# A change to a kernel

A Trainium2 kernel in raw Bass. Each change is traced through the code before it is run; then its result is given, and at the end why.

## The inputs

From the reference program:

~~~python
kernel_name = 'mk_adaln_attn_ffn_d1_seqx_r8_0d362e'
~~~

The reference program's inputs, by name, type and shape:

~~~text
x: float32 [32, 128, 128]
cond_64: float32 [32, 64]
fside_16xSxS_0: float32 [16, 128, 128]
mask_BxS_bk0: bool [32, 128]
L0_cond_wt: float32 [8, 128]
L0_cond_wg: float32 [8, 64]
L0_cond_w_gate: float32 [8, 128, 64]
L0_cond_w_up: float32 [8, 128, 64]
L0_cond_w_down: float32 [8, 64, 128]
L0_cond_sw_gate: float32 [128, 128]
L0_cond_sw_up: float32 [128, 128]
L0_cond_sw_down: float32 [128, 128]
L0_attn_ln_g: float32 [128]
L0_attn_ln_b: float32 [128]
L0_attn_in_proj_w: float32 [512, 128]
L0_attn_conv_w: float32 [256, 1, 4]
L0_attn_conv_b: float32 [256]
L0_attn_x_proj_w: float32 [40, 256]
L0_attn_dt_proj_w: float32 [256, 8]
L0_attn_dt_proj_b: float32 [256]
L0_attn_A_log: float32 [256, 16]
L0_attn_D: float32 [256]
L0_attn_out_proj_w: float32 [128, 256]
L0_cond2_g_in: float32 [128]
L0_cond2_null_attn_bias: float32 [16]
L0_cond2_Wq: float32 [128, 1024]
L0_cond2_Wkv: float32 [128, 128]
L0_cond2_Wo: float32 [1024, 128]
L0_cond2_g_out: float32 [128]
L0_ffn_router_W: float32 [128, 15]
L0_ffn_router_b: float32 [15]
L0_ffn_sW1: float32 [128, 128]
L0_ffn_sb1: float32 [128]
L0_ffn_sW2: float32 [128, 128]
L0_ffn_sb2: float32 [128]
L0_ffn_eW1: float32 [15, 128, 128]
L0_ffn_eb1: float32 [15, 128]
L0_ffn_eW2: float32 [15, 128, 128]
L0_ffn_eb2: float32 [15, 128]
~~~

## The kernel

This version passes the check below. Parts that the changes do not touch are left out, as marked.

~~~python
from contextlib import ExitStack
import concourse.bass as bass
from concourse import mybir
ALU = mybir.AluOpType
ACT = mybir.ActivationFunctionType
AX = mybir.AxisListType
F32 = mybir.dt.float32
BF16 = mybir.dt.bfloat16
U8 = mybir.dt.uint8
P = 128
GB = 4
T = GB * P
EPS = 1e-5
NEG = -1.0e30
TAPS = 4
NS = 16
NH, DH = 16, 64
EA, KA = 8, 2
ED, KD = 15, 3
DTR = 8
LEAK = 0.01
CLAMP = 30.0
WORK = 5
SENT = -1.0
def head_at(pos):
    quad, j = divmod(pos, 4)
    return 8 * (quad // 2) + 2 * j + quad % 2
class Steps:
    def __init__(self, sem, names):
        self.sem, self.names, self.no, self.next = sem, names, {n: i for i, n in enumerate(names)}, 0
        assert len(self.no) == len(names)
    def done(self, name):
        assert self.names[self.next] == name, (self.names[self.next], name)
        self.next = (self.next + 1) % len(self.names)
        return self.sem, 1
    def at(self, name, g=0):
        return self.sem, g * len(self.names) + self.no[name] + 1
class WorkBanks:
    def __init__(self, uses, before=()):
        n = len(uses)
        assert len(set(uses)) == n and n >= WORK
        self.last = uses[-WORK:]
        self.bank = {u: (i - n) % WORK for i, u in enumerate(uses)}
        self.prev = {}
        holder = {i: (u, True) for i, u in enumerate(before)}
        for u in uses:
            self.prev[u] = holder.get(self.bank[u])
            holder[self.bank[u]] = (u, False)
SHIFT = {"mix": 3, "pre": 2, "scan": 2, "att": 1, "ffn": 0}
STAGES = ("mix", "pre", "scan", "att", "ffn")
SLOTS = [
    [("ffn", "acc-1"), ("ffn", "e0"), ("att", "q3"), ("att", "q4"), ("mix", "router")],
    [("ffn", "e1"), ("att", "q5"), ("att", "q6"), ("mix", "cwA")],
    [("ffn", "e2"), ("att", "q7"), ("att", "k"), ("att", "v")],
    [("ffn", "e3"), ("att", "S0")],
    [("ffn", "e4"), ("att", "S1"), ("att", "P0")],
    [("ffn", "e5"), ("att", "T0"), ("mix", "m0"), ("att", "V0")],
    [("ffn", "e6"), ("att", "S2"), ("att", "O0"), ("att", "P1")],
    [("ffn", "e7"), ("att", "T1"), ("att", "W0"), ("att", "V1")],
    [("ffn", "e8"), ("att", "S3"), ("att", "O1"), ("att", "P2")],
    [("ffn", "e9"), ("att", "T2"), ("att", "W1"), ("mix", "m1"), ("att", "V2")],
    [("ffn", "e10"), ("att", "P3"), ("att", "O2"), ("mix", "m2"), ("att", "W2")],
    [("ffn", "e11"), ("att", "T3"), ("mix", "m3"), ("att", "V3")],
    [("ffn", "e12"), ("att", "O3"), ("att", "W3")],
    [("ffn", "e13"), ("ffn", "e14")],
    [("ffn", "acc14"), ("mix", "m4"), ("ffn", "fin")],
    [("mix", "moe"), ("mix", "norm")],
]
assert len(SLOTS) == NS
SCHEDULE = [
    ("pre", "u0"), ("pre", "u1"), ("ffn", "keep"), ("ffn", "norm"), ("att", "op"), ("pre", "xy"), ("att", "norm"),
    ("pre", "su0"), ("pre", "su1"), ("pre", "r0"), ("pre", "r1"), ("ffn", "xfT"), ("pre", "bc"), ("att", "xn2T"),
    ("ffn", "lgD"), ("pre", "d"), ("att", "q0"), ("ffn", "router"), ("pre", "sp"), ("mix", "xT"), ("mix", "lgA"),
    ("att", "q1"), ("att", "q2"), ("ffn", "cwD"), ("ffn", "z15"), ("scan", "start"),
    *[item for s, others in enumerate(SLOTS) for item in [("scan", s), *others]],
    ("scan", "end"), ("mix", "xnT"),
]
PV_HEADS = [(0, 6), (6, 11), (11, 16)]
FFN_EXPERTS = [f"e{e}" for e in range(ED)]
def router_steps(k):
    return (["mx", "ls"] + [f"top{b}" for b in range(GB)] + ["cut"] + [f"rest{b}" for b in range(GB)]
            + ["sel", "z"] + (["d", "ds"] if k == KA else []) + ["ri", "cw", "hi", "r", "mid", "lo"])
NORM_V = [f"{w}{b}" for w in ("st", "mv", "xn") for b in range(GB)]
NORM_A = ["lnv", "rstd"]
PE_STEPS = {
    "mix": {"xT": ["xT"], "lgA": ["lgA"], "cwA": ["cwA"], **{f"m{k}": [f"gate{k}", f"up{k}", f"wide{k}"] for k in range(4)},
            "m4": ["gate4", "up4"], "moe": ["moe"], "xnT": ["xnT"]},
    "pre": {"u0": ["u0"], "u1": ["u1"], "r0": ["r0"], "r1": ["r1"], "bc": ["bc"], "d": ["d0", "d1"]},
    "scan": {"start": ["b0"], **{s: [f"c{s}"] + ([f"b{s + 1}"] if s + 1 < NS else []) for s in range(NS)}},
    "att": {"op": ["op"], "xn2T": ["xn2T"], **{f"q{k}": [f"q{k}"] for k in range(8)}, "k": ["k"], "v": ["v"],
            **{f"S{b}": [f"s{i}_{b}" for i in range(4)] for b in range(GB)},
            **{f"T{b}": [f"t{i}_{b}" for i in range(4)] for b in range(GB)},
            **{f"V{b}": [f"pv{i}_{b}" for i in range(3)] for b in range(GB)},
            **{f"O{b}": [f"o{i}_{b}" for i in range(2)] for b in range(GB)},
            **{f"W{b}": [f"wo_{b}"] for b in range(GB)}},
# ... lines 96 to 98 left out
}
ACT_STEPS = {
    "mix": {"xT": ["xT"], "router": ["exp"], "cwA": ["cw3"], **{f"m{k}": [f"gate{k}"] for k in range(5)}, "moe": ["y"],
            "norm": NORM_A, "xnT": ["xnT"]},
    "pre": {"su0": ["u0"], "su1": ["u1"], "r0": ["r0"], "r1": ["r1"], "bc": ["bc_hi", "dt", "bc_mid"],
            "sp": ["e0", "sp0", "e1", "sp1"]},
    "scan": {"start": ["decay0"], **{s: [f"decay{s + 1}"] for s in range(NS - 1)}},
    "att": {"norm": NORM_A, "xn2T": ["xnT"], **{f"q{k}": [f"q{k}"] for k in range(8)}, "k": ["k"], "v": ["v", "null"],
            **{f"P{b}": [f"p_{b}", f"pn_{b}"] for b in range(GB)},
            **{f"T{b}": [f"t{i}_{b}" for i in range(4)] for b in range(GB)},
            **{f"O{b}": [f"o{i}_{b}" for i in range(2)] for b in range(GB)},
            **{f"W{b}": [f"wo_{b}"] for b in range(GB)}},
    "ffn": {"keep": ["keep"], "norm": NORM_A, "xfT": ["xfT"], "router": ["exp"], "cwD": ["cw3"], "z15": ["h15"],
            **{f"e{e}": [f"h{e}"] for e in range(ED)}, "fin": ["ff"]},
}
DVE_STEPS = {
    "mix": {"lgA": ["lg"], "router": router_steps(KA), **{f"m{k}": [f"lk{k}", f"gu{k}", f"h{k}"] for k in range(4)}, "m4": ["lk4", "h4"],
            "norm": NORM_V},
    "pre": {"bc": ["bc_r", "bc_lo"], "d": ["cl0", "cl1"], "sp": ["de0", "de1", "du"]},
    "scan": {"start": ["drive0"], **{s: [f"state{s}"] + ([f"drive{s + 1}"] if s + 1 < NS else []) + [f"read{s}"]
                                     for s in range(NS)}, "end": ["yd0", "yd1", "yg"]},
    "att": {"op": ["x2"], "norm": NORM_V, "v": ["mask"],
            **{f"S{b}": [f"s{i}_{b}" for i in range(4)] + [f"mx_{b}", f"mn_{b}"] for b in range(GB)},
            **{f"V{b}": [f"{v}{i}_{b}" for i in range(3) for v in ("den", "rden", "on")] for b in range(GB)}},
    "ffn": {"norm": NORM_V, "lgD": ["lg"], "router": router_steps(KD), **{f"e{e}": [f"c{e}"] for e in range(ED)}, "fin": ["out"]},
}
POOL_STEPS = {
    "pre": {"xy": ["xy"]},
    "scan": {s: [f"y{s}"] for s in range(1, NS)},
    "att": {f"S{b}": [f"null_{b}", f"sub_{b}"] for b in range(GB)},
}
SETUP_USES = ["s_conv0", "s_conv1", "s_res", "s_out", "s_xp", "s_dt", "s_small", "s_cond", "s_crow"]
def first(g):
    return isinstance(g, int) and g == 0
def in_order(table, stage):
    return [step for st, item in SCHEDULE if st == stage for step in table[stage].get(item, [])]
def body_uses(stages):
    return [(st, u) for st, item in SCHEDULE if st in stages and st != "scan"
            for u in PE_STEPS[st].get(item, []) if not u.startswith("acc")]
def mixture_block_kernel(nc, A, out):
    x, cond_64, fside, mask = A["x"], A["cond_64"], A["fside_16xSxS_0"], A["mask_BxS_bk0"]
    NB = x.shape[0]
    NG = NB // GB
    assert x.shape[1] == P and x.shape[2] == P and NB % GB == 0
    with ExitStack() as ctx:
        def sb(name, shape, dt=F32):
            return ctx.enter_context(nc.sbuf_tensor(name, shape, dt))
        def sem(name):
            return ctx.enter_context(nc.semaphore(name))
        work = [ctx.enter_context(nc.psum_tensor(f"work{i}", [P, 512], F32)) for i in range(WORK)]
        b_wide = ctx.enter_context(nc.psum_tensor("b_wide", [P, 512], F32))
        c_wide = ctx.enter_context(nc.psum_tensor("c_wide", [P, 512], F32))
        ffn_sum = ctx.enter_context(nc.psum_tensor("ffn_sum", [P, 512], F32))
# ... lines 152 to 180 left out
        conv_b, dt_b, d_skip = cols[:, 0:2], cols[:, 2:4], cols[:, 4:6]
# ... lines 182 to 202 left out
        stats = {st: sb(f"stats_{st}", [P, GB, 6]) for st in ("mix", "att", "ffn")}
        mv = {st: sb(f"mv_{st}", [P, GB, 2]) for st in ("mix", "att", "ffn")}
        rstd = {st: sb(f"rstd_{st}", [P, GB]) for st in ("mix", "att", "ffn")}
        xn_n = {st: sb(f"xn_n_{st}", [P, GB, P]) for st in ("mix", "att", "ffn")}
# ... lines 207 to 209 left out
        mx = {st: sb(f"mx_{st}", [P, GB]) for st in both}
        zs = {st: sb(f"zs_{st}", [P, GB]) for st in both}
        ds_ = sb("ds_", [P, GB])
        pr = {"mix": sb("pr_mix", [P, GB, 16]), "ffn": sb("pr_ffn", [P, GB, 24])}
# ... lines 214 to 218 left out
        cw3_t = {"mix": sb("cw3_t_mix", [3 * EA, T], BF16), "ffn": sb("cw3_t_ffn", [3 * ED, T], BF16)}
# ... lines 220 to 222 left out
        xy = sb("xy", [P, GB, P])
        xn_t = sb("xn_t", [P, GB, TAPS - 1 + P])
        u_c = sb("u_c", [P, 2, T])
        res_s = sb("res_s", [P, 2, T])
# ... lines 227 to 231 left out
        decay = sb("decay", [P, 2, 2 * T])
        chain = sb("chain", [P, 3, 2 * T])
        y_sum = sb("y_sum", [P, 2 * T])
# ... lines 235 to 242 left out
        sc = sb("sc", [P, 2, NH, P])
        smax = sb("smax", [P, 2, NH])
# ... lines 245 to 276 left out
        pe_mix, pe_pre, pe_scan, pe_att, pe_ffn = (pe_s[st] for st in STAGES)
        act_mix, act_pre, act_scan, act_att, act_ffn = (act_s[st] for st in STAGES)
        dve_mix, dve_pre, dve_scan, dve_att, dve_ffn = (dve_s[st] for st in STAGES)
        pool_pre, pool_scan, pool_att = (pool_s[st] for st in ("pre", "scan", "att"))
# ... lines 281 to 300 left out
        def stages_of(i):
            return tuple(st for st in STAGES if 0 <= i + SHIFT[st] < NG)
        LOOP = (1, NG - 3)
        assert all(stages_of(i) == STAGES for i in range(*LOOP))
        banks_of = {}
        before = [("set", u) for u in set_banks.last]
# ... lines 307 to 311 left out
        def run_bodies(eng, body):
            for i in range(-3, LOOP[0]):
                body(i, banks_of[i], stages_of(i))
            with eng.Fori(*LOOP) as i:
                body(i, banks_of[LOOP[0]], STAGES)
            for i in range(LOOP[1], NG):
                body(i, banks_of[i], stages_of(i))
        block = ctx.enter_context(nc.Block())
        def row(ap):
            return ap.rearrange("(a n) -> a n", a=1)
# ... lines 322 to 372 left out
        ALL_LOADED = 16 * len(loads)
        CONSTS = 14
# ... lines 375 to 400 left out
        def _(pool):
            pool.memset(ident[:], 0.0).then_inc(consts, 1)
            for t, v in ((ones_row, 1.0), (ones_bf, 1.0), (eps_col, EPS), (pr["mix"], SENT), (pr["ffn"], SENT),
                         (xn_t, 0.0), (cw3["mix"], 0.0), (cw3["ffn"], 0.0), (v_a, 1.0), (decay, 0.0)):
                pool.memset(t[:], v).then_inc(consts, 1)
            pool.memset(dtw_n[:, :, 0:96], 0.0).then_inc(consts, 1)
            pool.wait_ge(consts, 1)
            pool.affine_select(out=ident[:], in_=ident[:], compare_op=ALU.not_equal, fill=1.0, base=0,
                               pattern=[[-1, P]], channel_multiplier=1).then_inc(consts, 1)
            pool.wait_ge(loaded, ALL_LOADED)
            pool.affine_select(out=bias[:], in_=bias[:], compare_op=ALU.is_ge, fill=NEG, base=0,
                               pattern=[[0, NH], [-1, P]], channel_multiplier=1).then_inc(consts, 1)
            def body(i, banks, stages):
                for stage, item in SCHEDULE:
# ... lines 415 to 417 left out
                    if item == "xy":
                        if not first(g):
                            pool.wait_ge(*dve_att.at("x2", g - 1))
                        pool.wait_ge(*act_mix.at("y", g))
                        pool.wait_ge(x_loaded, 16 * (g + 1))
                        pool.tensor_tensor(xy[:], x_n[:], y_n[:], ALU.add).then_inc(*pool_pre.done("xy"))
                    elif stage == "scan":
                        s = item
                        if s == 1:
                            if not first(g):
                                pool.wait_ge(*dve_scan.at("yd1", g - 1))
                            pool.wait_ge(*dve_scan.at("read1", g))
                            pool.tensor_tensor(y_sum[:], chain[:, 0, :], chain[:, 1, :],
                                               ALU.add).then_inc(*pool_scan.done("y1"))
                        else:
                            pool.wait_ge(*pool_scan.at(f"y{s - 1}", g))
                            pool.wait_ge(*dve_scan.at(f"read{s}", g))
                            pool.tensor_tensor(y_sum[:], y_sum[:], chain[:, s % 3, :],
                                               ALU.add).then_inc(*pool_scan.done(f"y{s}"))
                    else:
                        b = int(item[1:])
                        s = b % 2
                        pool.wait_ge(*dve_att.at(f"mn_{b}", g))
                        pool.tensor_tensor(p_null[:, s, :], s_null[:, b, :], smax[:, s, :],
                                           ALU.subtract).then_inc(*pool_att.done(f"null_{b}"))
# ... lines 443 to 446 left out
        def _(act):
# ... lines 448 to 475 left out
            def normalise(stage, g):
                dve, mine = dve_s[stage], act_s[stage]
                act.wait_ge(*dve.at(f"mv{GB - 1}", g))
                act.activation(rstd[stage][:], mv[stage][:, :, 1], ACT.Ln, bias=eps_col[:]).then_inc(*mine.done("lnv"))
                act.wait_ge(*mine.at("lnv", g))
                act.activation(rstd[stage][:], rstd[stage][:], ACT.Exp, scale=-0.5).then_inc(*mine.done("rstd"))
            def weights_t(stage, use, n, src, g):
                act.wait_ge(*pe_s[stage].at(use, g))
                act.activation(cw3_t[stage][:], src[:].bitcast(BF16)[0:n, 0:T], copy).then_inc(*act_s[stage].done("cw3"))
            def mix(item, g, out_of):
# ... lines 486 to 501 left out
                elif item == "moe":
                    act.wait_ge(*pe_mix.at("moe", g))
                    if not first(g):
                        act.wait_ge(*pool_pre.at("xy", g - 1))
                    act.activation(y_n[:].rearrange("p b d -> p (b d)"), out_of("moe")[:],
                                   copy).then_inc(*act_mix.done("y"))
                elif item == "norm":
                    normalise("mix", g)
                elif item == "xnT":
                    act.wait_ge(*pe_mix.at("xnT", g))
                    act.activation(xn_t[:, :, TAPS - 1:], out_of("xnT")[:].rearrange("p (b s) -> p b s", b=GB),
                                   ACT.Identity, scale=ln_g, bias=ln_b).then_inc(*act_mix.done("xnT"))
            def pre(item, g, out_of):
                if item in ("su0", "su1"):
                    h = int(item[2:])
                    act.wait_ge(*pe_pre.at(f"u{h}", g))
                    act.activation(u_c[:, h, :], out_of(f"u{h}")[:], ACT.Silu,
                                   bias=conv_b[:, h:h + 1]).then_inc(*act_pre.done(f"u{h}"))
                elif item in ("r0", "r1"):
                    h = int(item[1:])
                    act.wait_ge(*pe_pre.at(f"r{h}", g))
                    act.activation(res_s[:, h, :], out_of(f"r{h}")[:], ACT.Silu).then_inc(*act_pre.done(f"r{h}"))
                    if h == 1:
                        act.preload_act_table_set("natural_log_exp_and_others")
                elif item == "bc":
                    act.wait_ge(*pe_pre.at("bc", g))
                    act.activation(bc3[:], out_of("bc")[0:96, :], copy).then_inc(*act_pre.done("bc_hi"))
                    act.activation(dt_s, out_of("bc")[96:104, :], copy).then_inc(*act_pre.done("dt"))
                    act.wait_ge(*dve_pre.at("bc_r", g))
                    act.activation(bc3[0:64, :], bc_r, copy).then_inc(*act_pre.done("bc_mid"))
                elif item == "sp":
                    for h in range(2):
                        act.wait_ge(*dve_pre.at(f"cl{h}", g))
                        act.activation(delta[:, h, :], delta[:, h, :], ACT.Exp).then_inc(*act_pre.done(f"e{h}"))
                        act.wait_ge(*act_pre.at(f"e{h}", g))
                        act.activation(delta[:, h, :], delta[:, h, :], ACT.Ln, bias=1.0).then_inc(*act_pre.done(f"sp{h}"))
            def scan(item, g, out_of):
                if item == "end" or item == NS - 1:
                    return
                s = 0 if item == "start" else item + 1
                if s == 0:
                    act.wait_ge(*dve_pre.at("de1", g))
                if s >= 2:
                    act.wait_ge(*dve_scan.at(f"state{s - 2}", g))
                elif not first(g):
                    act.wait_ge(*dve_scan.at(f"state{NS - 2 + s}", g - 1))
                for h in range(2):
                    view = decay[:, s % 2, h * T:(h + 1) * T].rearrange("p (b l) -> p b l", b=GB)
                    ins = act.activation(view[:, :, 1:], delta[:, h, :].rearrange("p (b l) -> p b l", b=GB)[:, :, 1:],
                                         ACT.Exp, scale=a_neg[:, h, s:s + 1])
                ins.then_inc(*act_scan.done(f"decay{s}"))
            def att(item, g, out_of):
                if item == "norm":
                    normalise("att", g)
                elif item == "xn2T":
                    act.wait_ge(*pe_att.at("xn2T", g))
                    act.activation(x2n_t[:], out_of("xn2T")[:], copy, scale=g_in).then_inc(*act_att.done("xnT"))
                elif item[0] == "q":
                    k = int(item[1:])
                    act.wait_ge(*pe_att.at(f"q{k}", g))
                    act.activation(q_t[:, k, :], out_of(f"q{k}")[:], copy,
                                   scale=DH ** -0.5).then_inc(*act_att.done(f"q{k}"))
                elif item == "k":
                    act.wait_ge(*pe_att.at("k", g))
                    act.activation(k_t[:], out_of("k")[:], copy).then_inc(*act_att.done("k"))
                elif item == "v":
                    act.wait_ge(*pe_att.at("v", g))
                    vn = out_of("v")[:, 0:GB * (DH + NH)].rearrange("p (b n) -> p b n", b=GB)
                    act.activation(v_a[:, :, 0:DH], vn[:, :, 0:DH], copy).then_inc(*act_att.done("v"))
                    act.activation(s_null[:], vn[:, :, DH:], copy).then_inc(*act_att.done("null"))
                elif item[0] == "P":
                    b = int(item[1:])
                    s = b % 2
                    act.wait_ge(*pool_att.at(f"sub_{b}", g))
                    act.activation(sc[:, s], sc[:, s], ACT.Exp).then_inc(*act_att.done(f"p_{b}"))
                    act.activation(p_null[:, s, :], p_null[:, s, :], ACT.Exp).then_inc(*act_att.done(f"pn_{b}"))
                elif item[0] == "T":
                    b = int(item[1:])
                    for i in range(4):
                        act.wait_ge(*pe_att.at(f"t{i}_{b}", g))
                        act.activation(p_t[:, 4 * i:4 * i + 4, :].rearrange("p h i -> p (h i)"),
                                       out_of(f"t{i}_{b}")[:], copy).then_inc(*act_att.done(f"t{i}_{b}"))
                elif item[0] == "O":
                    b = int(item[1:])
                    for i in range(2):
                        act.wait_ge(*pe_att.at(f"o{i}_{b}", g))
                        act.activation(o_t[:, 4 * i:4 * i + 4, :].rearrange("p k i -> p (k i)"),
                                       out_of(f"o{i}_{b}")[:], copy).then_inc(*act_att.done(f"o{i}_{b}"))
                elif item[0] == "W":
                    b = int(item[1:])
                    act.wait_ge(*pe_att.at(f"wo_{b}", g))
                    act.activation(a_n[:, b, :], out_of(f"wo_{b}")[:, 0:P], copy).then_inc(*act_att.done(f"wo_{b}"))
# ... lines 594 to 625 left out
            def body(i, banks, stages):
                for stage, item in SCHEDULE:
                    if stage in stages:
                        todo[stage](item, i + SHIFT[stage], lambda use: work[banks.bank[(stage, use)]])
            run_bodies(act, body)
        @block.vector
        def _(dve):
# ... lines 633 to 664 left out
            def normalise(stage, src, g, gaps):
                mine, others = dve_s[stage], act_s[stage]
                for b in range(GB):
                    dve.bn_stats(stats[stage][:, b, :], src[:, b, :]).then_inc(*mine.done(f"st{b}"))
                dve.wait_ge(*mine.at(f"st{GB - 1}", g))
                dve.memset(gap[:, gaps:gaps + 1], 0.0)
                for b in range(GB):
                    dve.bn_aggr(mv[stage][:, b, :], stats[stage][:, b, :]).then_inc(*mine.done(f"mv{b}"))
                dve.wait_ge(*others.at("rstd", g))
                for b in range(GB):
                    dve.tensor_scalar(xn_n[stage][:, b, :], src[:, b, :], mv[stage][:, b, 0:1], rstd[stage][:, b:b + 1],
                                      ALU.subtract, ALU.mult).then_inc(*mine.done(f"xn{b}"))
# ... lines 677 to 682 left out
                dve.tensor_reduce(mx_[:], lg_[:, :, 0:E], AX.X, ALU.max).then_inc(*mine.done("mx"))
# ... lines 684 to 722 left out
                    dve.tensor_tensor(lg["mix"][:, :, 0:EA], out_of("lgA")[:, 0:GB * EA].rearrange("p (b e) -> p b e", b=GB),
                                      cond_logits[:, bass.ds(g * GB, GB), :], ALU.add).then_inc(*dve_mix.done("lg"))
# ... lines 725 to 745 left out
            def pre(item, g, out_of):
                if item == "bc":
                    dve.wait_ge(*act_pre.at("dt", g))
                    dve.tensor_tensor(bc_r, out_of("bc")[0:64, :], bc3[0:64, :],
                                      ALU.subtract).then_inc(*dve_pre.done("bc_r"))
                    dve.wait_ge(*act_pre.at("bc_mid", g))
                    dve.tensor_tensor(bc3[0:32, :], bc_dt[0:32, :], bc3[0:32, :],
                                      ALU.subtract).then_inc(*dve_pre.done("bc_lo"))
                elif item == "d":
                    for h in range(2):
                        dve.wait_ge(*pe_pre.at(f"d{h}", g))
                        dve.tensor_scalar(delta[:, h, :], out_of(f"d{h}")[:], dt_b[:, h:h + 1], CLAMP, ALU.add,
                                          ALU.min).then_inc(*dve_pre.done(f"cl{h}"))
                elif item == "sp":
                    for h in range(2):
                        dve.wait_ge(*act_pre.at(f"sp{h}", g))
                        dve.scalar_tensor_tensor(out=delta[:, h, :], in0=out_of(f"d{h}")[:], scalar=dt_b[:, h:h + 1],
                                                 in1=delta[:, h, :], op0=ALU.add,
                                                 op1=ALU.max).then_inc(*dve_pre.done(f"de{h}"))
                    dve.wait_ge(*dve_pre.at("de1", g))
                    dve.tensor_tensor(du[:], delta[:], u_c[:], ALU.mult).then_inc(*dve_pre.done("du"))
            def scan(item, g, out_of):
                def drive_of(s):
                    dve.wait_ge(*pe_scan.at(f"b{s}", g))
                    if s >= 3:
                        dve.wait_ge(*pool_scan.at(f"y{max(s - 3, 1)}", g))
                    dve.tensor_tensor(chain[:, s % 3, :].rearrange("p (h t) -> p h t", h=2), du[:],
                                      b_wide[:].unsqueeze(1).to_broadcast([P, 2, T]),
                                      ALU.mult).then_inc(*dve_scan.done(f"drive{s}"))
                if item == "start":
                    dve.wait_ge(*dve_pre.at("du", g))
                    drive_of(0)
                elif item == "end":
                    dve.wait_ge(*pool_scan.at(f"y{NS - 1}", g))
                    for h in range(2):
                        dve.scalar_tensor_tensor(out=u_c[:, h, :], in0=u_c[:, h, :], scalar=d_skip[:, h:h + 1],
                                                 in1=y_sum[:, h * T:(h + 1) * T], op0=ALU.mult,
                                                 op1=ALU.add).then_inc(*dve_scan.done(f"yd{h}"))
                    dve.wait_ge(*dve_scan.at("yd1", g))
                    dve.tensor_tensor(u_c[:], u_c[:], res_s[:], ALU.mult).then_inc(*dve_scan.done("yg"))
                else:
                    s = item
                    dve.wait_ge(*dve_scan.at(f"drive{s}", g))
                    dve.wait_ge(*act_scan.at(f"decay{s}", g))
                    dve.tensor_tensor_scan(chain[:, s % 3, :], decay[:, s % 2, :], chain[:, s % 3, :], 0.0,
                                           ALU.mult, ALU.add).then_inc(*dve_scan.done(f"state{s}"))
                    if s + 1 < NS:
                        drive_of(s + 1)
                    dve.wait_ge(*dve_scan.at(f"state{s}", g))
                    dve.wait_ge(*pe_scan.at(f"c{s}", g))
                    dve.tensor_tensor(chain[:, s % 3, :].rearrange("p (h t) -> p h t", h=2),
                                      chain[:, s % 3, :].rearrange("p (h t) -> p h t", h=2),
                                      c_wide[:].unsqueeze(1).to_broadcast([P, 2, T]),
                                      ALU.mult).then_inc(*dve_scan.done(f"read{s}"))
            def att(item, g, out_of):
                if item == "op":
                    dve.wait_ge(*pe_att.at("op", g))
                    dve.wait_ge(*pool_pre.at("xy", g))
                    if not first(g):
                        dve.wait_ge(*act_ffn.at("keep", g - 1))
                    dve.tensor_tensor(x2_n[:], out_of("op")[:].rearrange("p (b d) -> p b d", b=GB), xy[:],
                                      ALU.add).then_inc(*dve_att.done("x2"))
                elif item == "norm":
                    dve.wait_ge(*dve_att.at("x2", g))
                    normalise("att", x2_n, g, 1)
                elif item == "v":
                    dve.wait_ge(mask_loaded, 16 * (g + 1))
                    dve.tensor_scalar(key_mask[:], mask_u8[:], -1.0, -NEG, ALU.add,
                                      ALU.mult).then_inc(*dve_att.done("mask"))
                elif item[0] == "S":
                    b = int(item[1:])
                    s = b % 2
                    for i in range(4):
                        dve.wait_ge(*pe_att.at(f"s{i}_{b}", g))
                        dve.tensor_tensor(sc[:, s, 4 * i:4 * i + 4, :],
                                          out_of(f"s{i}_{b}")[:].rearrange("p (h j) -> p h j", h=4),
                                          bias[:, 4 * i:4 * i + 4, :], ALU.add).then_inc(*dve_att.done(f"s{i}_{b}"))
                    dve.wait_ge(*dve_att.at(f"s3_{b}", g))
                    dve.tensor_reduce(smax[:, s, :], sc[:, s], AX.X, ALU.max).then_inc(*dve_att.done(f"mx_{b}"))
                    dve.wait_ge(*dve_att.at(f"mx_{b}", g))
                    dve.wait_ge(*act_att.at("null", g))
                    dve.tensor_tensor(smax[:, s, :], smax[:, s, :], s_null[:, b, :],
                                      ALU.max).then_inc(*dve_att.done(f"mn_{b}"))
                elif item[0] == "V":
                    b = int(item[1:])
                    s = b % 2
                    dve.wait_ge(*act_att.at(f"pn_{b}", g))
                    for i, (h0, h1) in enumerate(PV_HEADS):
                        n = h1 - h0
                        dve.wait_ge(*pe_att.at(f"pv{i}_{b}", g))
                        pv = out_of(f"pv{i}_{b}")[:, 0:n * (DH + 1)].rearrange("p (h d) -> p h d", h=n)
                        dve.tensor_tensor(den[:, h0:h1], pv[:, :, DH], p_null[:, s, h0:h1],
                                          ALU.add).then_inc(*dve_att.done(f"den{i}_{b}"))
                        dve.wait_ge(*dve_att.at(f"den{i}_{b}", g))
                        dve.reciprocal(den[:, h0:h1], den[:, h0:h1]).then_inc(*dve_att.done(f"rden{i}_{b}"))
                        dve.wait_ge(*dve_att.at(f"rden{i}_{b}", g))
                        dve.tensor_tensor(o_n[:, h0:h1, :], pv[:, :, 0:DH],
                                          den[:, h0:h1].unsqueeze(2).to_broadcast([P, n, DH]),
                                          ALU.mult).then_inc(*dve_att.done(f"on{i}_{b}"))
            def ffn(item, g, out_of):
                if item == "norm":
# ... lines 847 to 850 left out
                    dve.tensor_copy(lg["ffn"][:, :, 0:ED],
                                    out_of("lgD")[:, 0:GB * ED].rearrange("p (b e) -> p b e", b=GB)
                                    ).then_inc(*dve_ffn.done("lg"))
# ... lines 854 to 864 left out
                    dve.tensor_tensor(x2_kept[:], out_of("fin")[:].rearrange("p (b d) -> p b d", b=GB), x2_kept[:],
                                      ALU.add).then_inc(*dve_ffn.done("out"))
            todo = {"mix": mix, "pre": pre, "scan": scan, "att": att, "ffn": ffn}
            def body(i, banks, stages):
                for stage, item in SCHEDULE:
                    if stage in stages:
                        todo[stage](item, i + SHIFT[stage], lambda use: work[banks.bank[(stage, use)]])
            run_bodies(dve, body)
        @block.tensor
        def _(pe):
            pe.wait_ge(loaded, ALL_LOADED)
            pe.wait_ge(consts, CONSTS)
            def set_claim(use):
                if set_banks.prev[use]:
                    steps, name = released[set_banks.prev[use][0]]
                    pe.wait_ge(*steps.at(name))
                return work[set_banks.bank[use]]
# ... lines 882 to 920 left out
            def seq(t, b):
                return t[:, b * P:(b + 1) * P]
            def to_features(o, src):
                for b in range(GB):
                    ins = pe.transpose(seq(o, b), src[:, b, :], ident[:])
                return ins
            def parts_to_rows(o, parts):
                for b in range(GB):
                    ins = pe.transpose(o[:].bitcast(BF16)[:, b * P:(b + 1) * P], parts[:, b, :], ident_bf[:])
                return ins
            def product(o, lhsT, rhs):
                return pe.matmul(o[:], lhsT, rhs, start=True, stop=True)
# ... lines 933 to 972 left out
            def pre(item, g, claim):
                if item in ("u0", "u1"):
                    h = int(item[1:])
                    o = claim(item)
                    pe.wait_ge(*act_mix.at("xnT", g))
                    for k in range(TAPS):
                        ins = pe.matmul(o[:].rearrange("p (b s) -> p b s", b=GB), conv_t[:, k, h, :],
                                        xn_t[:, :, k:k + P], start=(k == 0), stop=(k == TAPS - 1))
                    ins.then_inc(*pe_pre.done(item))
                elif item in ("r0", "r1"):
                    o = claim(item)
                    pe.matmul(o[:].rearrange("p (b s) -> p b s", b=GB), res_t[:, int(item[1:]), :],
                              xn_t[:, :, TAPS - 1:], start=True, stop=True).then_inc(*pe_pre.done(item))
                elif item == "bc":
                    o = claim("bc")
                    pe.wait_ge(*act_pre.at("u1", g))
                    for h in range(2):
                        ins = pe.matmul(o[0:104, :], xp_t[:, h, :], u_c[:, h, :], start=(h == 0), stop=(h == 1))
                    ins.then_inc(*pe_pre.done("bc"))
                elif item == "d":
                    for h in range(2):
                        o = claim(f"d{h}")
                        pe.wait_ge(*act_pre.at("dt", g))
                        pe.matmul(o[:], dtw_t[96:104, h, :], dt_s, start=True, stop=True,
                                  tile_position=(96, 0)).then_inc(*pe_pre.done(f"d{h}"))
            def scan(item, g, claim):
                def widen(psum, name, row, read_by):
                    if read_by is not None:
                        pe.wait_ge(*read_by)
                    pe.matmul(psum[:], sel_bc[:, row:row + 1].to_broadcast([96, P]), bc3[:], start=True,
                              stop=True).then_inc(*pe_scan.done(name))
                if item == "start":
                    pe.wait_ge(*dve_pre.at("bc_lo", g))
                    widen(b_wide, "b0", 0, None if first(g) else dve_scan.at(f"drive{NS - 1}", g - 1))
                elif item != "end":
                    s = item
                    widen(c_wide, f"c{s}", NS + s, dve_scan.at(f"read{s - 1}", g) if s else
                          None if first(g) else dve_scan.at(f"read{NS - 1}", g - 1))
                    if s + 1 < NS:
                        widen(b_wide, f"b{s + 1}", s + 1, dve_scan.at(f"drive{s}", g))
            def att(item, g, claim):
                if item == "op":
                    o = claim("op")
                    pe.wait_ge(*dve_scan.at("yg", g))
                    for b in range(GB):
                        for h in range(2):
                            ins = pe.matmul(seq(o, b), u_c[:, h, b * P:(b + 1) * P], out_t[:, h, :],
                                            start=(h == 0), stop=(h == 1))
                    ins.then_inc(*pe_att.done("op"))
                elif item == "xn2T":
                    o = claim("xn2T")
                    pe.wait_ge(*dve_att.at(f"xn{GB - 1}", g))
                    to_features(o, xn_n["att"]).then_inc(*pe_att.done("xn2T"))
                elif item[0] == "q":
                    o = claim(item)
                    k = int(item[1:])
                    pe.wait_ge(*act_att.at("xnT", g))
                    product(o, w_q[:, k * P:(k + 1) * P], x2n_t[:]).then_inc(*pe_att.done(item))
                elif item == "k":
                    product(claim("k"), w_k2[:].rearrange("p a d -> p (a d)"), x2n_t[:]).then_inc(*pe_att.done("k"))
                elif item == "v":
                    o = claim("v")
# ... lines 1035 to 1089 left out
                def accumulate(e):
                    pe.wait_ge(*dve_ffn.at(f"c{e}", g))
                    pe.matmul(ffn_sum[:], f_w2[:, e, :], fh[:, e % 3, :], start=False,
                              stop=(e == ED - 1)).then_inc(*pe_ffn.done(f"acc{e}"))
# ... lines 1094 to 1134 left out
            def body(i, banks, stages):
                def claim(stage, use):
                    (before, name), between = banks.prev[(stage, use)]
                    steps, step = released[name]
                    pe.wait_ge(*steps.at(step, 0 if before == "set" else i + SHIFT[before] - between))
                    return work[banks.bank[(stage, use)]]
                for stage, item in SCHEDULE:
                    if stage in stages:
                        todo[stage](item, i + SHIFT[stage], lambda use: claim(stage, use))
            run_bodies(pe, body)
def kernel(**inputs):
# ... lines 1146 to 1151 left out
    for name, value in inputs.items():
        a = _np.ascontiguousarray(value)
        arrays[f"in_{name}_dram"] = a
        args[name] = nc.dram_tensor(f"in_{name}_dram", a.shape, _mybir.dt.from_np(a.dtype), kind="ExternalInput").ap()
    shape = inputs["x"].shape
    out = nc.dram_tensor("out_0_dram", shape, _mybir.dt.from_np(_np.dtype("float32")), kind="ExternalOutput").ap()
# ... lines 1158 to 1161 left out
~~~

## The check

Each version is built for the chip and then run in the instruction-level simulator with its race detector on. The run must end, and the outputs must be finite and agree with the reference within bounds. A version can fail by a data race, a semaphore race, a deadlock, NaN or inf, wrong values, a read of memory that it has not written, or a refusal by the build. The simulator fills memory that was never written with NaN and refuses most reads of bytes that still belong to an earlier tile.

## Change 1, to the kernel above

~~~diff
--- before.py
+++ after.py
@@ -49,31 +49,31 @@
 SHIFT = {"mix": 3, "pre": 2, "scan": 2, "att": 1, "ffn": 0}
 STAGES = ("mix", "pre", "scan", "att", "ffn")
 SLOTS = [
-    [("ffn", "acc-1"), ("ffn", "e0"), ("att", "q3"), ("att", "q4"), ("mix", "router")],
-    [("ffn", "e1"), ("att", "q5"), ("att", "q6"), ("mix", "cwA")],
-    [("ffn", "e2"), ("att", "q7"), ("att", "k"), ("att", "v")],
-    [("ffn", "e3"), ("att", "S0")],
-    [("ffn", "e4"), ("att", "S1"), ("att", "P0")],
-    [("ffn", "e5"), ("att", "T0"), ("mix", "m0"), ("att", "V0")],
-    [("ffn", "e6"), ("att", "S2"), ("att", "O0"), ("att", "P1")],
-    [("ffn", "e7"), ("att", "T1"), ("att", "W0"), ("att", "V1")],
-    [("ffn", "e8"), ("att", "S3"), ("att", "O1"), ("att", "P2")],
-    [("ffn", "e9"), ("att", "T2"), ("att", "W1"), ("mix", "m1"), ("att", "V2")],
-    [("ffn", "e10"), ("att", "P3"), ("att", "O2"), ("mix", "m2"), ("att", "W2")],
-    [("ffn", "e11"), ("att", "T3"), ("mix", "m3"), ("att", "V3")],
-    [("ffn", "e12"), ("att", "O3"), ("att", "W3")],
-    [("ffn", "e13"), ("ffn", "e14")],
-    [("ffn", "acc14"), ("mix", "m4"), ("ffn", "fin")],
-    [("mix", "moe"), ("mix", "norm")],
+    ([("ffn", "acc-1"), ("ffn", "e0")], [("att", "q3"), ("att", "q4")], [("mix", "router"), ("att", "q5")]),
+    ([("ffn", "e1")], [("att", "q6"), ("att", "q7")], [("mix", "cwA"), ("att", "k")]),
+    ([("ffn", "e2")], [("att", "v")], [("mix", "m0")]),
+    ([("ffn", "e3")], [("att", "S0")], []),
+    ([("ffn", "e4")], [("att", "S1")], []),
+    ([("ffn", "e5")], [("att", "P0"), ("mix", "m1")], [("att", "T0")]),
+    ([("ffn", "e6")], [("att", "V0")], [("mix", "m2")]),
+    ([("ffn", "e7")], [("att", "P1"), ("att", "S2")], [("att", "O0")]),
+    ([("ffn", "e8")], [("att", "T1")], [("att", "W0")]),
+    ([("ffn", "e9")], [("att", "V1")], [("mix", "m3")]),
+    ([("ffn", "e10")], [("att", "P2"), ("att", "S3")], [("att", "O1")]),
+    ([("ffn", "e11")], [("att", "T2")], [("att", "W1")]),
+    ([("ffn", "e12")], [("att", "V2")], [("mix", "m4")]),
+    ([("ffn", "e13")], [("att", "P3"), ("mix", "moe")], [("att", "O2"), ("att", "T3"), ("mix", "norm")]),
+    ([("ffn", "e14")], [("att", "V3")], [("att", "W2")]),
+    ([("ffn", "acc14"), ("mix", "xnT")], [("att", "O3")], [("ffn", "fin"), ("att", "W3")]),
 ]
 assert len(SLOTS) == NS
 SCHEDULE = [
-    ("pre", "u0"), ("pre", "u1"), ("ffn", "keep"), ("ffn", "norm"), ("att", "op"), ("pre", "xy"), ("att", "norm"),
-    ("pre", "su0"), ("pre", "su1"), ("pre", "r0"), ("pre", "r1"), ("ffn", "xfT"), ("pre", "bc"), ("att", "xn2T"),
-    ("ffn", "lgD"), ("pre", "d"), ("att", "q0"), ("ffn", "router"), ("pre", "sp"), ("mix", "xT"), ("mix", "lgA"),
-    ("att", "q1"), ("att", "q2"), ("ffn", "cwD"), ("ffn", "z15"), ("scan", "start"),
-    *[item for s, others in enumerate(SLOTS) for item in [("scan", s), *others]],
-    ("scan", "end"), ("mix", "xnT"),
+    ("ffn", "keep"), ("ffn", "norm"), ("pre", "u0"), ("scan", "end"), ("ffn", "xfT"), ("pre", "u1"), ("att", "op"), ("pre", "su0"),
+    ("pre", "r0"), ("pre", "su1"), ("pre", "xy"), ("pre", "r1"), ("pre", "bc"), ("att", "norm"), ("ffn", "lgD"),
+    ("pre", "d"), ("att", "xn2T"), ("ffn", "router"), ("pre", "sp"), ("mix", "xT"), ("att", "q0"), ("att", "q1"),
+    ("ffn", "cwD"), ("mix", "lgA"), ("ffn", "z15"), ("att", "q2"), ("scan", "start"),
+    *[item for s, (a, b, c) in enumerate(SLOTS)
+      for item in [("scan", f"h{s}"), *a, ("scan", f"d{s}"), *b, ("scan", f"r{s}"), *c]],
 ]
 PV_HEADS = [(0, 6), (6, 11), (11, 16)]
 FFN_EXPERTS = [f"e{e}" for e in range(ED)]
@@ -86,7 +86,7 @@
     "mix": {"xT": ["xT"], "lgA": ["lgA"], "cwA": ["cwA"], **{f"m{k}": [f"gate{k}", f"up{k}", f"wide{k}"] for k in range(4)},
             "m4": ["gate4", "up4"], "moe": ["moe"], "xnT": ["xnT"]},
     "pre": {"u0": ["u0"], "u1": ["u1"], "r0": ["r0"], "r1": ["r1"], "bc": ["bc"], "d": ["d0", "d1"]},
-    "scan": {"start": ["b0"], **{s: [f"c{s}"] + ([f"b{s + 1}"] if s + 1 < NS else []) for s in range(NS)}},
+    "scan": {"start": ["b0"], **{f"h{s}": [f"b{s + 1}"] for s in range(NS - 1)}, **{f"d{s}": [f"c{s}"] for s in range(NS)}},
     "att": {"op": ["op"], "xn2T": ["xn2T"], **{f"q{k}": [f"q{k}"] for k in range(8)}, "k": ["k"], "v": ["v"],
             **{f"S{b}": [f"s{i}_{b}" for i in range(4)] for b in range(GB)},
             **{f"T{b}": [f"t{i}_{b}" for i in range(4)] for b in range(GB)},
@@ -102,7 +102,7 @@
             "norm": NORM_A, "xnT": ["xnT"]},
     "pre": {"su0": ["u0"], "su1": ["u1"], "r0": ["r0"], "r1": ["r1"], "bc": ["bc_hi", "dt", "bc_mid"],
             "sp": ["e0", "sp0", "e1", "sp1"]},
-    "scan": {"start": ["decay0"], **{s: [f"decay{s + 1}"] for s in range(NS - 1)}},
+    "scan": {"start": ["decay0"], **{f"h{s}": [f"decay{s + 1}"] for s in range(NS - 1)}},
     "att": {"norm": NORM_A, "xn2T": ["xnT"], **{f"q{k}": [f"q{k}"] for k in range(8)}, "k": ["k"], "v": ["v", "null"],
             **{f"P{b}": [f"p_{b}", f"pn_{b}"] for b in range(GB)},
             **{f"T{b}": [f"t{i}_{b}" for i in range(4)] for b in range(GB)},
@@ -115,16 +115,17 @@
     "mix": {"lgA": ["lg"], "router": router_steps(KA), **{f"m{k}": [f"lk{k}", f"gu{k}", f"h{k}"] for k in range(4)}, "m4": ["lk4", "h4"],
             "norm": NORM_V},
     "pre": {"bc": ["bc_r", "bc_lo"], "d": ["cl0", "cl1"], "sp": ["de0", "de1", "du"]},
-    "scan": {"start": ["drive0"], **{s: [f"state{s}"] + ([f"drive{s + 1}"] if s + 1 < NS else []) + [f"read{s}"]
-                                     for s in range(NS)}, "end": ["yd0", "yd1", "yg"]},
+    "scan": {"start": ["drive0"], **{f"h{s}": [f"state{s}"] for s in range(NS)},
+             **{f"d{s}": [f"drive{s + 1}"] for s in range(NS - 1)}, **{f"r{s}": [f"read{s}"] for s in range(NS)},
+             "end": ["yd0", "yd1", "yg"]},
     "att": {"op": ["x2"], "norm": NORM_V, "v": ["mask"],
-            **{f"S{b}": [f"s{i}_{b}" for i in range(4)] + [f"mx_{b}", f"mn_{b}"] for b in range(GB)},
+            **{f"S{b}": [f"s0_{b}"] + [f"{w}_{b}" for i in (1, 2, 3) for w in (f"s{i}", f"mx{i - 1}")] + [f"mx3_{b}", f"mn_{b}"] for b in range(GB)},
             **{f"V{b}": [f"{v}{i}_{b}" for i in range(3) for v in ("den", "rden", "on")] for b in range(GB)}},
     "ffn": {"norm": NORM_V, "lgD": ["lg"], "router": router_steps(KD), **{f"e{e}": [f"c{e}"] for e in range(ED)}, "fin": ["out"]},
 }
 POOL_STEPS = {
     "pre": {"xy": ["xy"]},
-    "scan": {s: [f"y{s}"] for s in range(1, NS)},
+    "scan": {f"r{s}": [f"y{s}"] for s in range(1, NS)},
     "att": {f"S{b}": [f"null_{b}", f"sub_{b}"] for b in range(GB)},
 }
 SETUP_USES = ["s_conv0", "s_conv1", "s_res", "s_out", "s_xp", "s_dt", "s_small", "s_cond", "s_crow"]
@@ -422,7 +423,7 @@
                         pool.wait_ge(x_loaded, 16 * (g + 1))
                         pool.tensor_tensor(xy[:], x_n[:], y_n[:], ALU.add).then_inc(*pool_pre.done("xy"))
                     elif stage == "scan":
-                        s = item
+                        s = int(item[1:])
                         if s == 1:
                             if not first(g):
                                 pool.wait_ge(*dve_scan.at("yd1", g - 1))
@@ -536,9 +537,9 @@
                         act.wait_ge(*act_pre.at(f"e{h}", g))
                         act.activation(delta[:, h, :], delta[:, h, :], ACT.Ln, bias=1.0).then_inc(*act_pre.done(f"sp{h}"))
             def scan(item, g, out_of):
-                if item == "end" or item == NS - 1:
+                if item not in ACT_STEPS["scan"]:
                     return
-                s = 0 if item == "start" else item + 1
+                s = 0 if item == "start" else int(item[1:]) + 1
                 if s == 0:
                     act.wait_ge(*dve_pre.at("de1", g))
                 if s >= 2:
@@ -783,20 +784,27 @@
                                                  op1=ALU.add).then_inc(*dve_scan.done(f"yd{h}"))
                     dve.wait_ge(*dve_scan.at("yd1", g))
                     dve.tensor_tensor(u_c[:], u_c[:], res_s[:], ALU.mult).then_inc(*dve_scan.done("yg"))
-                else:
-                    s = item
+                elif item[0] == "h":
+                    s = int(item[1:])
                     dve.wait_ge(*dve_scan.at(f"drive{s}", g))
                     dve.wait_ge(*act_scan.at(f"decay{s}", g))
                     dve.tensor_tensor_scan(chain[:, s % 3, :], decay[:, s % 2, :], chain[:, s % 3, :], 0.0,
                                            ALU.mult, ALU.add).then_inc(*dve_scan.done(f"state{s}"))
-                    if s + 1 < NS:
-                        drive_of(s + 1)
+                elif item[0] == "d":
+                    if int(item[1:]) + 1 < NS:
+                        drive_of(int(item[1:]) + 1)
+                else:
+                    s = int(item[1:])
                     dve.wait_ge(*dve_scan.at(f"state{s}", g))
                     dve.wait_ge(*pe_scan.at(f"c{s}", g))
                     dve.tensor_tensor(chain[:, s % 3, :].rearrange("p (h t) -> p h t", h=2),
                                       chain[:, s % 3, :].rearrange("p (h t) -> p h t", h=2),
                                       c_wide[:].unsqueeze(1).to_broadcast([P, 2, T]),
                                       ALU.mult).then_inc(*dve_scan.done(f"read{s}"))
+            def maxima(b, s, i, g):
+                dve.wait_ge(*dve_att.at(f"s{i}_{b}", g))
+                dve.tensor_reduce(smax[:, s, 4 * i:4 * i + 4], sc[:, s, 4 * i:4 * i + 4, :], AX.X,
+                                  ALU.max).then_inc(*dve_att.done(f"mx{i}_{b}"))
             def att(item, g, out_of):
                 if item == "op":
                     dve.wait_ge(*pe_att.at("op", g))
@@ -820,9 +828,10 @@
                         dve.tensor_tensor(sc[:, s, 4 * i:4 * i + 4, :],
                                           out_of(f"s{i}_{b}")[:].rearrange("p (h j) -> p h j", h=4),
                                           bias[:, 4 * i:4 * i + 4, :], ALU.add).then_inc(*dve_att.done(f"s{i}_{b}"))
-                    dve.wait_ge(*dve_att.at(f"s3_{b}", g))
-                    dve.tensor_reduce(smax[:, s, :], sc[:, s], AX.X, ALU.max).then_inc(*dve_att.done(f"mx_{b}"))
-                    dve.wait_ge(*dve_att.at(f"mx_{b}", g))
+                        if i:
+                            maxima(b, s, i - 1, g)
+                    maxima(b, s, 3, g)
+                    dve.wait_ge(*dve_att.at(f"mx3_{b}", g))
                     dve.wait_ge(*act_att.at("null", g))
                     dve.tensor_tensor(smax[:, s, :], smax[:, s, :], s_null[:, b, :],
                                       ALU.max).then_inc(*dve_att.done(f"mn_{b}"))
@@ -1004,12 +1013,14 @@
                 if item == "start":
                     pe.wait_ge(*dve_pre.at("bc_lo", g))
                     widen(b_wide, "b0", 0, None if first(g) else dve_scan.at(f"drive{NS - 1}", g - 1))
-                elif item != "end":
-                    s = item
+                elif item[0] == "h":
+                    s = int(item[1:])
+                    if s + 1 < NS:
+                        widen(b_wide, f"b{s + 1}", s + 1, dve_scan.at(f"drive{s}", g))
+                elif item[0] == "d":
+                    s = int(item[1:])
                     widen(c_wide, f"c{s}", NS + s, dve_scan.at(f"read{s - 1}", g) if s else
                           None if first(g) else dve_scan.at(f"read{NS - 1}", g - 1))
-                    if s + 1 < NS:
-                        widen(b_wide, f"b{s + 1}", s + 1, dve_scan.at(f"drive{s}", g))
             def att(item, g, claim):
                 if item == "op":
                     o = claim("op")
~~~

### Trace

1. The diff in order.
 a. `SLOTS` becomes triples. The att and mix items move: `m0` to slot 2, `m4` to 12, `moe` and `norm` to 13, `xnT` to 15. This touches the rotation of the five work banks.
 b. `SCHEDULE` moves `("scan", "end")` from the tail to the fourth place, before `u1`, `op` and `su0`. Each slot now emits `h{s}`, a, `d{s}`, b, `r{s}`, c.
 c. The step tables for PE, ACT, DVE and Pool split scan into h, d and r keys. DVE att replaces `mx_{b}` with `mx0_{b}`..`mx3_{b}`.
 d. Pool and ACT scan parse the number from the item.
 e. DVE scan is split into three branches. `end` keeps its body.
 f. `maxima` does four partial reduces into `smax[:, s, 4i:4i+4]`.
 g. PE scan issues `b{s+1}` under h and `c{s}` under d.

2. Do the step names still match their emission order? For DVE scan, `in_order` walks the new `SCHEDULE`, so the names start with `yd0`=1, `yd1`=2, `yg`=3. After them come `drive0`=4, `state0`=5, `drive1`=6, `read0`=7, and so on. There are 3+16+16+16=51 names. For s=15, `d15` has no DVE step and `drive_of(16)` is guarded. The emission order agrees with the list, so the assert in `done` holds. PE has `b0`, then `b1`, `c0`, `b2`, `c1`..., and at the end `h15` is empty and `c15` follows. That is 32 names in the same order. ACT: `item not in ACT_STEPS["scan"]` returns for `end`, `h15`, d and r, which leaves 16 decays. Pool has y1..y15. The filter lines of Pool's body are left out, so the handling of `r0` is not visible.

3. Which group does the moved `end` serve? DVE's body is printed: `todo[stage](item, i + SHIFT[stage], ...)`. `SHIFT["scan"]` stays 2, so `end` in body i gets g=i+2, the same g as `start` and the h, d and r items of that body. In the old schedule `end` came after slot 15 of that g. Now it comes before `("scan", "start")` of that g.

4. First trips by hand. In body i=-3, `stages_of(-3)` is mix alone (0 <= 0; pre and scan give -1), so no scan item runs. In body i=-2, mix has g=1 and pre and scan have g=0. DVE walks the list: `keep` and `norm` of ffn are not in the stages and `u0` has no DVE work. Then comes `("scan", "end")` with g=0, whose first line is `dve.wait_ge(*pool_scan.at(f"y{NS - 1}", g))`, a wait for pool_scan >= 0*15+15 = 15.

5. Who raises pool_scan to 15? Only the Pool tensor_tensors y1..y15 of g=0 do, through `then_inc(*pool_scan.done(...))`. y1 of g=0 waits on `dve_scan.at("read1", g)`. By the numbering of step 2, `read1` of g=0 is 10: drive0 4, state0 5, drive1 6, read0 7, state1 8, drive2 9, read1 10. That increment belongs to DVE instructions that stand after `end` in the same DVE stream. The Trainium skill's big-picture page states that each engine has its own instruction stream with its own program counter and synchronises only by semaphores, and its PSUM page calls the VectorE queue strict FIFO. So DVE cannot step over its wait to reach `read1`. Pool needs DVE's 10 while DVE, at 0, needs Pool's 15.

6. Could an earlier group or another increment satisfy the wait? g=0 is the first scan group and pool_scan starts at zero. No printed line outside Pool's scan branch calls `pool_scan.done`. `first(g)` does not guard this wait. The left-out lines of the builder do not alter the g that the printed DVE `body` passes. Nothing opens the cycle.

7. How do the consumers of `end` number it? PE `op` runs in body i with att g=i+1 and waits `dve_scan.at("yg", g)`, meaning 51g+3. Pool's y1 waits `dve_scan.at("yd1", g - 1)`. Both want the scan output of the earlier group after its slots, so they would suit an `end` that runs for group i+1. The call gives group i+2. This confirms the mismatch and shows no second way around the wait.

8. Does a fault come earlier, in body -3 or at the start of -2? Mix in -3 runs `xT`, `lgA`, `router` (slot 0), `cwA` (slot 1), `m0` (2), `m1` (5), `m2` (6), `m3` (9), `m4` (12), `moe` and `norm` (13), `xnT` (15). That respects the dependencies. ACT `y` at g=0 skips the xy wait by `first(g)`. PE `xnT` follows `norm`, and ACT's write of `xn_t` waits on `pe_mix.at("xnT", g)`. The mix arithmetic is partly left out but unchanged. In -2, PE issues `u0`, `u1` and `r0` after `act_mix.at("xnT", 0)`. ACT writes `u_c` and `res_s`. PE issues `bc`, and ACT then stops at `dve_pre.at("bc_r", g)` because DVE is stuck. With DVE held in front of `end`, nothing reads `u_c` in conflict with `su0`.

9. The work banks. `WorkBanks` derives them from `body_uses`, which excludes scan and reads the same SCHEDULE. Distinct names remain and the item set is unchanged, so its assert holds. Claims wait on the previous holder's release. `released` is left out; the only renamed att steps are the maxima, and these read SBUF `sc`, not a bank.

10. Are the split maxima sound? `maxima(b, s, i-1)` waits for `s{i-1}_{b}` and reads four heads of `sc`. The output [P,4] fits `smax[:, s, 4i:4i+4]`. The last wait, `mx3_{b}`, is on a counter raised in order by the one DVE queue. The names run s0, s1, mx0, s2, mx1, s3, mx2, mx3, mn, matching the loop. The operands are SBUF fp32, legal on VectorE. This closes.

11. The h/d split on PE. `b{s+1}` waits `drive{s}` before overwriting `b_wide`, and `c{s}` waits `read{s-1}` before overwriting `c_wide`. DVE's `d` waits `b{s+1}` and its `r` waits `c{s}`. Inside a slot PE emits `b{s+1}` before DVE's `drive{s+1}` needs it. Slots alone would move forward, but DVE never reaches them.

12. Forecast: the cycle of steps 4 and 5 depends on no timing and is met in body -2 of every run. DVE waits for `y15` of group 0 before issuing the drives and reads that Pool needs for `y1`. No race or refusal was found ahead of it. The run is expected to stop as a deadlock.

Verdict before the run: it deadlocks (chance of passing: 3 in 100).

### Result

The version deadlocked.

~~~text
DeadlockException: Deadlock detected!
simulate(): machine quiescent with 55 timeline(s) still parked — deadlock:
  core 0 I-126: parked on SemWait { wait: SyncWait { sync_type: semaphore, id: 123, ant_name: Some("pool_pre"), wait_mode: sem_ge_imm, wait_value: Some(2), wait_reg: None }, receive_overhead_ns: 0 }
  core 0 I-211: parked on SemWait { wait: SyncWait { sync_type: semaphore, id: 120, ant_name: Some("dve_scan"), wait_mode: sem_ge_imm, wait_value: Some(10), wait_reg: None }, receive_overhead_ns: 35 }
  core 0 I-2331: parked on SemWait { wait: SyncWait { sync_type: semaphore, id: 124, ant_name: Some("pool_scan"), wait_mode: sem_ge_imm, wait_value: Some(15), wait_reg: None }, receive_overhead_ns: 7 }
[cut]
~~~

## Trying a fix

Steps 4, 5 and 7 found this: I-2331 is DVE's `end` awaiting pool_scan 15, and I-211 is Pool's `y1` awaiting dve_scan 10. `end` must use att's group and counter. The message is cut; I-126, pool_pre 2, likely waits downstream.

~~~diff
--- before.py
+++ after.py
@@ -69,5 +69,5 @@
 assert len(SLOTS) == NS
 SCHEDULE = [
-    ("ffn", "keep"), ("ffn", "norm"), ("pre", "u0"), ("scan", "end"), ("ffn", "xfT"), ("pre", "u1"), ("att", "op"), ("pre", "su0"),
+    ("ffn", "keep"), ("ffn", "norm"), ("pre", "u0"), ("att", "end"), ("ffn", "xfT"), ("pre", "u1"), ("att", "op"), ("pre", "su0"),
     ("pre", "r0"), ("pre", "su1"), ("pre", "xy"), ("pre", "r1"), ("pre", "bc"), ("att", "norm"), ("ffn", "lgD"),
     ("pre", "d"), ("att", "xn2T"), ("ffn", "router"), ("pre", "sp"), ("mix", "xT"), ("att", "q0"), ("att", "q1"),
@@ -117,7 +117,6 @@
     "pre": {"bc": ["bc_r", "bc_lo"], "d": ["cl0", "cl1"], "sp": ["de0", "de1", "du"]},
     "scan": {"start": ["drive0"], **{f"h{s}": [f"state{s}"] for s in range(NS)},
-             **{f"d{s}": [f"drive{s + 1}"] for s in range(NS - 1)}, **{f"r{s}": [f"read{s}"] for s in range(NS)},
-             "end": ["yd0", "yd1", "yg"]},
-    "att": {"op": ["x2"], "norm": NORM_V, "v": ["mask"],
+             **{f"d{s}": [f"drive{s + 1}"] for s in range(NS - 1)}, **{f"r{s}": [f"read{s}"] for s in range(NS)}},
+    "att": {"end": ["yd0", "yd1", "yg"], "op": ["x2"], "norm": NORM_V, "v": ["mask"],
             **{f"S{b}": [f"s0_{b}"] + [f"{w}_{b}" for i in (1, 2, 3) for w in (f"s{i}", f"mx{i - 1}")] + [f"mx3_{b}", f"mn_{b}"] for b in range(GB)},
             **{f"V{b}": [f"{v}{i}_{b}" for i in range(3) for v in ("den", "rden", "on")] for b in range(GB)}},
@@ -427,5 +426,5 @@
                         if s == 1:
                             if not first(g):
-                                pool.wait_ge(*dve_scan.at("yd1", g - 1))
+                                pool.wait_ge(*dve_att.at("yd1", g - 1))
                             pool.wait_ge(*dve_scan.at("read1", g))
                             pool.tensor_tensor(y_sum[:], chain[:, 0, :], chain[:, 1, :],
@@ -517,4 +516,6 @@
                     h = int(item[2:])
                     act.wait_ge(*pe_pre.at(f"u{h}", g))
+                    if not first(g):
+                        act.wait_ge(*pe_att.at("op", g - 1))
                     act.activation(u_c[:, h, :], out_of(f"u{h}")[:], ACT.Silu,
                                    bias=conv_b[:, h:h + 1]).then_inc(*act_pre.done(f"u{h}"))
@@ -777,12 +778,4 @@
                     dve.wait_ge(*dve_pre.at("du", g))
                     drive_of(0)
-                elif item == "end":
-                    dve.wait_ge(*pool_scan.at(f"y{NS - 1}", g))
-                    for h in range(2):
-                        dve.scalar_tensor_tensor(out=u_c[:, h, :], in0=u_c[:, h, :], scalar=d_skip[:, h:h + 1],
-                                                 in1=y_sum[:, h * T:(h + 1) * T], op0=ALU.mult,
-                                                 op1=ALU.add).then_inc(*dve_scan.done(f"yd{h}"))
-                    dve.wait_ge(*dve_scan.at("yd1", g))
-                    dve.tensor_tensor(u_c[:], u_c[:], res_s[:], ALU.mult).then_inc(*dve_scan.done("yg"))
                 elif item[0] == "h":
                     s = int(item[1:])
@@ -807,5 +800,13 @@
                                   ALU.max).then_inc(*dve_att.done(f"mx{i}_{b}"))
             def att(item, g, out_of):
-                if item == "op":
+                if item == "end":
+                    dve.wait_ge(*pool_scan.at(f"y{NS - 1}", g))
+                    for h in range(2):
+                        dve.scalar_tensor_tensor(out=u_c[:, h, :], in0=u_c[:, h, :], scalar=d_skip[:, h:h + 1],
+                                                 in1=y_sum[:, h * T:(h + 1) * T], op0=ALU.mult,
+                                                 op1=ALU.add).then_inc(*dve_att.done(f"yd{h}"))
+                    dve.wait_ge(*dve_att.at("yd1", g))
+                    dve.tensor_tensor(u_c[:], u_c[:], res_s[:], ALU.mult).then_inc(*dve_att.done("yg"))
+                elif item == "op":
                     dve.wait_ge(*pe_att.at("op", g))
                     dve.wait_ge(*pool_pre.at("xy", g))
@@ -1025,5 +1026,5 @@
                 if item == "op":
                     o = claim("op")
-                    pe.wait_ge(*dve_scan.at("yg", g))
+                    pe.wait_ge(*dve_att.at("yg", g))
                     for b in range(GB):
                         for h in range(2):
~~~

The att shift makes `end` finish the group scanned in the previous body, including the last one, and both counters keep their order. The new `op` wait keeps `su0` from overwriting `u_c` while `end` and `op` still use the earlier group; ACT's attention norm gave that order before the move. `res_s` is ordered through PE's `op` and `r0`. Left-out filters and waits remain the risk, though the printed order looks sound. Chance of passing: 83 in 100.

The patched version passed the check.

The pass confirms that `("att", "end")`, with shift 1 and `dve_att` numbering, opens the cycle under the full check. The patched version was not run on a chip. "`end` must use att's group and counter" is too strong for the counter: a separate one would also do. The `op` wait was not tested alone; for `su1` it is redundant behind ACT's `r0`. The I-126 reading remains a guess.

## Why change 1 failed

The Trainium skill's PSUM page decides the cycle: the VectorE queue is strict FIFO, so an increment behind a wait cannot serve it. Before the change `end` stood after slot 15 of the same body, behind every read that Pool needed. A chip would hang too.

By the code, a second hazard lay behind it: a write to a reused buffer must be ordered after its last reader. PE issues `u0` before `op`, so ACT's wait for `u0` alone does not protect `u_c`. Before the change att `norm` stood ahead of `su0` on ACT and lent that order.

The trace in hindsight. The forecast was right, and by the right cause. Steps 3 to 5 decided it; both predicted wait values stand in the message. Step 7 also saw that the consumers suit group i+1, which is what the repair gives. Steps 2, 8 and 9 rested partly on left-out lines (Pool's filter, the mix arithmetic, `released`); the pass of the patched version supports them in the simulator. Step 8 looked only at the first group, where `su0` has no earlier `op` to overtake. The reuse of `u_c` shows only from the next group on, and no run had that hazard alone.

To carry over. When an item moves ahead of its producers in a software-pipelined schedule, check that the group it serves was produced in an earlier body, and trace by hand the first body in which it is active. Then list which waits other items had lent by position, such as an earlier `norm` guarding a buffer's reuse.
